# A change to a kernel

A Trainium2 kernel in raw Bass. Each change is traced through the code before it is run; then its result is given, and at the end why.

## The inputs

From the reference program:

~~~python
kernel_name = 'mk_conv_preact_d4_conv_nchw64_r2_c9aec5'
~~~

The reference program's inputs, by name, type and shape:

~~~text
x: float32 [4, 32, 96, 96]
L0_conv_w_qkv: float32 [96, 32]
L0_conv_rel_h: float32 [1, 14, 1, 4]
L0_conv_rel_w: float32 [1, 1, 14, 4]
L1_conv_W_ih: float32 [512, 32]
L1_conv_W_hh: float32 [512, 128]
L1_conv_b_ih: float32 [512]
L1_conv_b_hh: float32 [512]
L1_conv_W_lin: float32 [32, 128]
L1_conv_b_lin: float32 [32]
L2_conv_p_w: float32 [18, 32, 3, 3]
L2_conv_p_b: float32 [18]
L2_conv_m_w: float32 [9, 32, 3, 3]
L2_conv_m_b: float32 [9]
L2_conv_conv_w: float32 [32, 32, 3, 3]
L3_conv_M: float32 [8, 8]
~~~

## The kernel

This version passes the check below. Parts that the changes do not touch are left out, as marked.

~~~python
import itertools
from contextlib import ExitStack
import concourse.bass as bass
from concourse import mybir
F32 = mybir.dt.float32
BF16 = mybir.dt.bfloat16
I32 = mybir.dt.int32
U32 = mybir.dt.uint32
ALU = mybir.AluOpType
ACT = mybir.ActivationFunctionType
AX = mybir.AxisListType
P = 128
B, C, H, W = 4, 32, 96, 96
J = 4
R = H // J
# ... lines 16 to 18 left out
BLOCK = 8
# ... lines 20 to 22 left out
NB = 6
KEYS = WIN * WIN
HKEYS = KEYS // 2
QS = BLOCK * BLOCK
SCOLS = NB * BLOCK + 2 * HALO
NTERM = 6
ROWS = NTERM * 2 * D
NT = R // BLOCK
NG = 2 * NT
NU = NG * J
KR = 4
SLOTS = 3
PSLOTS = 4
K_TERMS = (slice(0, 3), slice(3, 5), slice(5, 6))
STORES = 6
HID = 128
CHUNKS = ((0, 8), (8, 24), (24, 48), (48, 96))
# ... lines 40 to 46 stand in the diff
NOFF = 2 * NTAP
NOUT = NOFF + NTAP
BLK = 32
NCOL = W // BLK
TROWS = R + 2
TABLE = TROWS * PADW * J
MROWS = 8
CH = MROWS * NCOL
NCH = R // MROWS
UNITS = R * NCOL
GUNITS = NCOL
NGRP = UNITS // GUNITS
GN = GUNITS * BLK
ADDS = 2
NADD = NGRP // ADDS
# ... lines 62 to 77 left out
    of = {"q": G + 2, "k": G + 2, "v": G + 1, "o": G - 1}[kind]
# ... lines 79 to 83 left out
def misc_order():
    order = []
    for G in range(2):
        order += [("k", G, i) for i in range(3)] + [("q", G, 0)]
        if G == 0:
            order += [("v", 0, i) for i in range(3)]
    order += [("max", 0, 0), ("max", 1, 0)]
    for U in range(NU):
        for s in range(3):
            if s == 2 and U + 2 < NU:
                order.append(("max", U + 2, 0))
            if use_at(U // J, U % J, s):
                order.append(use_at(U // J, U % J, s))
    return order + [("o", NG - 1, 0), ("o", NG - 1, 1)]
MISC = misc_order()
# ... lines 99 to 109 stand in the diff
        done = upto
    return due
def first_point(due, units):
    return next(i for i, n in enumerate(due) if n >= units)
def convolution_points(due):
    convolve_at, add_at = [], []
    for k in range(B * NGRP):
        at = first_point(due, GUNITS * (k + 1)) + 2
        if k % ADDS == 0 and k:
            at = max(at, add_at[-1] + 1)
        convolve_at.append(at)
        if k % ADDS == ADDS - 1:
            add_at.append(at + 2)
    return convolve_at, add_at
# ... lines 124 to 133 stand in the diff
    w_q, w_k, w_v, rel, head_mask, head_rows, ones_rows = l0
    w_ih, w_hh, b_ih, b_hh, w_lin, b_lin = l1
    conv_w, out_bias, pix_base, out_w, identity, quarter = l2
    m_left, m_right, same_block = l3
    tables = [nc.dram_tensor(f"sample_table{p}", [TABLE, 4 * C], F32, kind="Internal").ap() for p in range(B)]
    k_parts = nc.dram_tensor("k_parts", [2, P, NTERM, NB * KEYS], BF16, kind="Internal").ap()
    q_parts = nc.dram_tensor("q_parts", [2, P, NTERM, NB * 2 * QS], BF16, kind="Internal").ap()
    x_parts = nc.dram_tensor("x_parts", [2, P, 3, W, R], BF16, kind="Internal").ap()
    ctx = ExitStack()
    with ctx:
        def sb(name, shape, dt=F32, where=ctx):
            return where.enter_context(nc.sbuf_tensor(name, shape, dt))
        def sem(name):
            return ctx.enter_context(nc.semaphore(name))
        x = sb("x", [P, B, XR, W])
# ... lines 149 to 200 left out
        with ExitStack() as a1:
# ... lines 202 to 210 left out
            whh = sb("whh", [HID, 4 * HID], where=a1)
            wlin = sb("wlin", [HID, C], where=a1)
        with ExitStack() as a2:
            near = sb("near", [P, TROWS + 1, PADW + 1], where=a2)
            tab = sb("tab", [PADW, TROWS, J, 4 * C], where=a2)
            base = sb("base", [P, NCH, CH, NOFF], where=a2)
            cw = sb("cw", [P, NTAP, J * BLK], where=a2)
# ... lines 218 to 243 left out
        lin_ps = [bank[5][:, 0:LIN * R], bank[6][:, 0:LIN * R]]
        lin_joint = bank[5][:, 0:2 * LIN * R]
# ... lines 246 to 249 left out
        x_loaded = [[sem(f"x_loaded{p}{i}") for i in range(3)] for p in range(B)]
# ... lines 251 to 295 left out
        x_added = sem("x_added")
# ... lines 297 to 302 left out
        steps_in = sem("steps_in")
# ... lines 304 to 313 left out
        lin_added = [sem(f"lin_added{a}") for a in range(2)]
        halo_in = sem("halo_in")
        base_in = sem("base_in")
        taps_in = sem("taps_in")
# ... lines 318 to 325 left out
        raw_done = sem("raw_done")
        mask_done = sem("mask_done")
        chain = sem("chain")
# ... lines 329 to 353 left out
        def _(sp):
            def load_x(p):
                for i in range(3):
                    rows = slice((0, 11, 19)[i], (11, 19, XR)[i])
                    sp.dma_start(x[:, p, rows, :], x_in[p, :, rows, :]).then_inc(x_loaded[p][i], 16)
            def store_k(p, G, i):
                GG = NG * p + G
                sp.wait_ge(*((k_cast, 2 * GG + i + 1) if i < 2 else (k_split, GG + 1)))
                terms = K_TERMS[i]
                sp.dma_start(k_parts[G % 2, :, terms, :],
                             kp[:, i].rearrange("p b n -> p (b n)").unsqueeze(1).to_broadcast(
                                 [P, terms.stop - terms.start, NB * KEYS])).then_inc(parts_stored[G % 2], 16)
            def store_q(p, G):
                sp.wait_ge(q_split, NG * p + G + 1)
                for terms in K_TERMS:
                    sp.dma_start(q_parts[G % 2, :, terms, :],
                                 qp[:, 0:terms.stop - terms.start].rearrange("p i b s q -> p i (b s q)")).then_inc(parts_stored[G % 2], 16)
            def stacks_free(p, G):
                for j in range(KR):
                    wait(sp, stacked[j], 32 * (NG * p + G - 1))
            def load_stack(p, U):
                G, j = U // J, U % J
                sp.wait_ge(parts_stored[G % 2], 16 * STORES * (NG // 2 * p + G // 2 + 1))
                wait(sp, st_done, NB * (NU * p + U - KR + 1))
                for stack, parts in ((kst[0:ROWS, j].rearrange("p a k n -> p a (k n)"), k_parts),
                                     (qst[0:ROWS, j].rearrange("p a k s q -> p a (k s q)"), q_parts)):
                    sp.dma_start(stack, parts[G % 2, C * j:C * (j + 1)].rearrange("(g r) t n -> (r t) g n", r=2 * D)).then_inc(
                        stacked[j], 16)
            def place_maxima(p, U):
                sp.wait_ge(m_split, 2 * (NU * p + U + 1))
                for i in range(2):
# ... lines 385 to 391 stand in the diff
                    store_q(p, G)
                    for i in range(3):
                        store_k(p, G, i)
                    if G == 0:
                        for U in range(KR):
                            load_stack(p, U)
                for U in range(2):
                    place_maxima(p, U)
                for U in range(NU):
                    G, b = U // J, U % J
                    if b == 2 and G + 2 < NG:
                        stacks_free(p, G + 2)
                        store_q(p, G + 2)
                    if U + KR < NU:
                        load_stack(p, U + KR)
                    if U + 2 < NU:
                        place_maxima(p, U + 2)
                    if b == 2 and G + 2 < NG:
                        store_k(p, G + 2, 0)
                    if b == 3 and G + 2 < NG:
# ... lines 412 to 420 stand in the diff
                        sp.wait_ge(part_ready, n + 1)
                        sp.dma_start(x_parts[a, :, :, first:last, :], part[:, a, :, 0:last - first, :]).then_inc(parts_out, 16)
                        sp.wait_ge(parts_out, 16 * (n + 1))
                        for row, piece in enumerate((0, 1, 2, 0)):
                            sp.dma_start(xs[C * row:C * (row + 1), a, :, first:last, :].rearrange("c j t f -> c j (t f)"),
                                         x_parts[a, :, piece, first:last, :].rearrange("(j c) t f -> c j (t f)", j=J)).then_inc(
# ... lines 427 to 433 stand in the diff
                sp.dma_start(cw[:, :, :].rearrange("p t o -> p (t o)"), conv_w).then_inc(taps_in, 16)
                sp.dma_start(x[C:P, p, HALO - 1, :], x[0:P - C, p, HALO + R - 1, :]).then_inc(halo_in, 16)
                sp.dma_start(x[0:P - C, p, HALO + R, :], x[C:P, p, HALO, :]).then_inc(halo_in, 16)
                rows_of = tables[p].rearrange("(r s j) k -> s r (j k)", s=PADW, j=J)
                for a, b, low, high in TSTORES:
                    sp.wait_ge(tab_low, len(TURNS) * p + low)
                    sp.wait_ge(tab_high, (len(TURNS) - 1) * p + high)
                    sp.dma_start(rows_of[:, a:b, :], tab[:, a:b].rearrange("s r j k -> s r (j k)")).then_inc(tab_stored, 16)
            def store_rows(p):
                for r in range(NT):
                    sp.wait_ge(row_added, 2 * (NT * p + r + 1))
                    sp.dma_start(out[p, :, BS * r:BS * (r + 1), :], image(p)[:, BS * r:BS * (r + 1), :]).then_inc(out_stored, 16)
            for p in range(B):
# ... lines 447 to 458 stand in the diff
            prepare(3)
            store_rows(2)
            store_rows(3)
            sp.wait_ge(out_stored, 16 * NT * B)
        @block.gpsimd
        def _(pool):
            n = 0
            def then(ins):
                nonlocal n
                ins.then_inc(pool_step, 1)
                n += 1
                pool.wait_ge(pool_step, n)
            pool.memset(eps[:, :], GN_EPS).then_inc(fills_set, 1)
            pool.wait_ge(temps_in, 16 * TEMPS)
# ... lines 473 to 490 left out
            for p in range(B):
                pool.wait_ge(tab_stored, 16 * len(TSTORES) * (p + 1))
                for u in range(UNITS):
                    uu = UNITS * p + u
# ... lines 495 to 505 left out
        def _(act):
            gn_count = 0
            for dst, src in ((quart[:, :], quarter), (wk[:, :], w_k), (wq[:, :], w_q), (wv[:, :], w_v), (relb[:, :], rel),
                             (hmask[:, :], head_mask), (ident[:, :], identity)):
                act.dma_start(dst, src).then_inc(consts_in, 16)
            for dst, src in ((wih, w_ih), (bias_a[0:96], b_ih), (bias_b[0:96], b_hh), (ml, m_left), (mr, m_right), (same, same_block)):
                act.dma_start(dst, src).then_inc(temps_in, 16)
            for dst, src in ((hrows[:, :, :, :, :].rearrange("p b k s c -> p (b k s c)"), head_rows),
                             (blin[:, :], b_lin), (wout[:, :, :].rearrange("p t o -> p (t o)"), out_w), (obias[:, :], out_bias)):
                act.dma_start(dst, src).then_inc(later_in, 16)
# ... lines 516 to 524 left out
            def attention(p):
# ... lines 526 to 558 left out
                def read_v(G, i):
                    act.wait_ge(misc_done, NM * p + MISC_NUMBER["v", G, i] + 1)
                    if NG * p + G >= 2:
                        act.wait_ge(pv_done, NB * (NU * p + J * (G - 1)))
                    act.activation(v[:, G % 2, 4 * i:4 * i + 4, :, :, 0:D].rearrange("p t b h d -> p t (b h) d"),
                                   misc_ps[0:HKEYS, :].rearrange("p (t m d) -> p t m d", t=4, d=D), ACT.Copy).then_inc(v_ready, 1)
                def read_o(G, i):
                    GG = NG * p + G
                    act.wait_ge(misc_done, NM * p + MISC_NUMBER["o", G, i] + 1)
                    wait(act, x_added, 2 * (GG - 1) + i + 1)
                    act.activation(sums_in[:, i].rearrange("p k n -> p (k n)"), misc_ps[:, 0:NB * QS], ACT.Copy).then_inc(sums_in_done, 1)
                def exps(U, blk):
                    n = NB * (NU * p + U) + blk
                    act.wait_ge(st_done, n + 1)
                    wait(act, pv_done, n - PSLOTS + 1)
# ... lines 574 to 580 stand in the diff
                windows(0)
                read_q(0)
                cast_q(0, 0)
                cast_k(0, 0)
                cast_q(0, 1)
                cast_k(0, 1)
                for i in range(3):
                    read_v(0, i)
                read_q(1)
                cast_q(1, 0)
                cast_k(1, 0)
                cast_q(1, 1)
                cast_k(1, 1)
                for U in range(NU):
                    G, b = U // J, U % J
# ... lines 596 to 618 left out
            def lstm(pair):
                def cast_part(k, a, i):
                    n = 2 * (len(CHUNKS) * pair + k) + a
                    T = CHUNKS[k][1] - CHUNKS[k][0]
                    if i == 0:
                        act.wait_ge(y_ready, n + 1)
                    else:
                        act.wait_ge(y_rest, n + 1)
                    act.activation(part[:, a, i, 0:T], xn[:, a, 0:T], ACT.Copy).then_inc(part_cast, 1)
                for a in range(2):
                    normalise()
                for k in range(2):
                    for i in range(2):
                        for a in range(2):
                            cast_part(k, a, i)
                for t in range(W):
                    tt = W * pair + t
                    h = W * (t % 2)
                    if JOINT[pair]:
                        act.wait_ge(g_done[0], tt + 1)
                        wait(act, prods_done[0], tt)
                        act.activation(gc[:, :, 0, :], gates_all[:, 2 * h:2 * h + 2 * W].rearrange("p (a n) -> p a n", a=2), ACT.Tanh)
                        act.wait_ge(ifo_done[0], tt + 1)
                        wait(act, hid_done[0], tt)
                        act.activation(sig[:, :, :, :].rearrange("p a g n -> p g a n"),
                                       gates_all[:, 512:2048].rearrange("p (g m) -> p g m", g=3)[:, :, 2 * h:2 * h + 2 * W].rearrange(
                                           "p g (a n) -> p g a n", a=2), ACT.Sigmoid).then_inc(ifo_act[0], 1)
                        act.wait_ge(cell_done[0], tt + 1)
                        act.activation(tcell[:, :, :], gc[:, :, 1, :], ACT.Tanh).then_inc(tanh_done[0], 1)
                    for a in range(0 if JOINT[pair] else 2):
                        act.wait_ge(g_done[a], tt + 1)
                        wait(act, prods_done[a], tt)
                        act.activation(gc[:, a, 0, :], gates[a][:, h:h + W], ACT.Tanh)
                        act.wait_ge(ifo_done[a], tt + 1)
                        wait(act, hid_done[a], tt)
                        act.activation(sig[:, a, :, :], gates[a][:, GATE_I:GATE_I + 6 * W].rearrange("p (g n) -> p g n", g=3)[:, :, h:h + W],
                                       ACT.Sigmoid).then_inc(ifo_act[a], 1)
                        act.wait_ge(cell_done[a], tt + 1)
                        act.activation(tcell[:, a, :], gc[:, a, 1, :], ACT.Tanh).then_inc(tanh_done[a], 1)
                    for k, at in ((2, 2), (3, 10)):
                        if t in (at, at + 1, at + 2, at + 3):
                            cast_part(k, (t - at) % 2, (t - at) // 2)
            def prepare(p):
# ... lines 662 to 673 left out
                def offsets(m):
                    n = NCH * p + m
# ... lines 676 to 681 left out
                def masks(m):
                    n = NCH * p + m
# ... lines 684 to 697 left out
                for m in range(NCH):
                    offsets(m)
                    masks(m)
            def transform(p):
                def normed(r):
                    n = NT * p + r
                    wait(act, row_turned, n - 1)
                    rows = x[:, p, HALO + BS * r:HALO + BS * (r + 1), :].rearrange("p h (c w) -> p c h w", w=PAIR)
                    act.activation(xr[:, r % 2].rearrange("p c (h w) -> p c h w", w=PAIR), rows, ACT.Identity,
                                   bias=shift[:, p % 2, 3:4], scale=rstd[:, p % 2, 3:4]).then_inc(row_normed, 1)
                def evacuate(r):
                    n = NT * p + r
                    act.wait_ge(row_turned, n + 1)
                    wait(act, row_multiplied, n - 1)
                    for i, (a, b) in enumerate(HALVES):
                        act.activation(xt[:, r % 2, a:b, :], t_ps[i][:, 0:P * (b - a)].rearrange("p (c n) -> p c n", n=P),
                                       ACT.Copy).then_inc(turned_out, 1)
                normalise()
                act.wait_ge(tab_stored, 16 * len(TSTORES) * (3, 3, 4, 4)[p])
                for r in range(NT):
                    normed(r)
                for r in range(NT):
# ... lines 720 to 731 stand in the diff
            prepare(3)
            transform(2)
            transform(3)
        @block.vector
        def _(dve):
            gn_count = 0
            records_made = 0
            point_count = 0
            units_done = 0
            adds_done = 0
            def combine(p, kind, records):
                nonlocal gn_count
                i = gn_count
                par = p % 2
                dve.wait_ge(stats_done, records_made)
# ... lines 747 to 788 left out
            def point():
# ... lines 790 to 795 left out
                while adds_done < B * NADD and ADD_AT[adds_done] <= i:
                    add_rows(adds_done)
                    adds_done += 1
            def points(n):
                for i in range(n):
                    point()
            def attention(p):
# ... lines 803 to 837 left out
                def row_max(U, j):
                    f = NB * (NU * p + U) + j
# ... lines 840 to 842 left out
                def split_max(U):
                    UU = NU * p + U
# ... lines 845 to 847 left out
                    src = misc_ps[0:2 * NB, 0:P]
                    dve.tensor_scalar(mparts[:, U % 2, 0, :], src, -1.0, None, ALU.mult).then_inc(m_split, 1)
                    dve.wait_ge(m_split, 2 * UU + 1)
                    dve.scalar_tensor_tensor(out=mparts[:, U % 2, 1, :], in0=src, scalar=-1.0, in1=mparts[:, U % 2, 0, :],
                                             op0=ALU.mult, op1=ALU.subtract).then_inc(m_split, 1)
                def read_sums(U):
                    UU = NU * p + U
# ... lines 855 to 860 left out
                def add_attention(G, i):
                    n = 2 * (NG * p + G) + i
                    dve.wait_ge(sums_in_done, n + 1)
                    dve.reciprocal(sums_in[:, i, 1, :], sums_in[:, i, 1, :]).then_inc(recip_done, 1)
                    dve.wait_ge(recip_done, n + 1)
                    dve.tensor_tensor(sums_in[:, i, 0, :], sums_in[:, i, 0, :], sums_in[:, i, 1, :], ALU.mult).then_inc(quot_done, 1)
                    dve.wait_ge(quot_done, n + 1)
                    top = BLOCK * (G // 2)
                    rows = image(p)[:, top:top + BLOCK, NB * BLOCK * (G % 2):NB * BLOCK * (G % 2 + 1)].rearrange(
                        "p i (t b j) -> p t b i j", b=2, j=BLOCK)[:, :, i]
                    dve.tensor_tensor(rows, sums_in[:, i, 0, :].rearrange("p (t i j) -> p t i j", i=BLOCK, j=BLOCK), rows,
                                      ALU.add).then_inc(x_added, 1)
                    if G % 2 == 1 and i == 1:
                        dve.wait_ge(x_added, n + 1)
                        for k in range(2):
                            half = top + BLOCK // 2 * k
                            record(p, 1, 2 * (G // 2) + k, image(p)[:, half:half + BLOCK // 2, :].rearrange("p h w -> p (h w)"))
# ... lines 878 to 884 stand in the diff
                    dve.wait_ge(x_loaded[p][i // 2], 16)
                    record(p, 0, i, image(p)[:, 4 * i:4 * i + 4, :].rearrange("p h w -> p (h w)"))
                point()
                combine(p, 0, 6)
                dve.tensor_scalar(x[0:C, p, 0:HALO, :], x[0:C, p, 0:HALO, :], 0.0, mean[0:C, p % 2, 0:1],
                                  ALU.mult, ALU.add).then_inc(pads_mean, 1)
                dve.tensor_scalar(x[P - C:P, p, HALO + R:XR, :], x[P - C:P, p, HALO + R:XR, :], 0.0, mean[P - C:P, p % 2, 0:1],
                                  ALU.mult, ALU.add).then_inc(pads_mean, 1)
                dve.wait_ge(consts_in, 16 * 7)
                dve.wait_ge(pads_mean, 2 * (p + 1))
                for G in range(2):
                    load_strip(G)
                for i in range(3):
                    read_k(0, i)
                rest_q(0)
# ... lines 900 to 922 left out
                for U in range(NU):
                    G, b = U // J, U % J
                    for s in range(3):
# ... lines 926 to 929 left out
                        if ahead < NU:
                            for k in range(2):
                                row_max(ahead, (2 * s + 2 + k) % NB)
                        if s == 2 and U + 2 < NU:
# ... lines 934 to 954 left out
            def lstm(pair):
# ... lines 956 to 972 left out
                def add_linear(g, a):
                    n = W // LIN * pair + g
                    p = 2 * pair + a
                    dve.wait_ge(lin_done[a], n + 1)
                    cols = image(p)[:, :, LIN * g:LIN * (g + 1)]
                    dve.scalar_tensor_tensor(out=cols, in0=lin_ps[a].rearrange("p (t f) -> p f t", f=R), scalar=blin[:, 0:1],
                                             in1=cols, op0=ALU.add, op1=ALU.add).then_inc(lin_added[a], 1)
                    if g % 2 == 1:
                        dve.wait_ge(lin_added[a], n + 1)
                        k = g // 2
                        record(p, 2, k, image(p)[:, :, 2 * LIN * k:2 * LIN * (k + 1)])
                def add_linear_joint(g):
                    n = W // LIN * pair + g
                    dve.wait_ge(lin_done[0], n + 1)
                    for a in range(2):
                        cols = image(2 * pair + a)[:, :, LIN * g:LIN * (g + 1)]
                        dve.scalar_tensor_tensor(out=cols, in0=lin_joint[:, LIN * R * a:LIN * R * (a + 1)].rearrange("p (t f) -> p f t", f=R),
                                                 scalar=blin[:, 0:1], in1=cols, op0=ALU.add, op1=ALU.add).then_inc(lin_added[a], 1)
                    if g % 2 == 1:
                        k = g // 2
                        for a in range(2):
                            dve.wait_ge(lin_added[a], n + 1)
                            record(2 * pair + a, 2, k, image(2 * pair + a)[:, :, 2 * LIN * k:2 * LIN * (k + 1)])
# ... lines 996 to 1011 left out
                for t in range(W):
                    tt = W * pair + t
                    if JOINT[pair]:
# ... lines 1015 to 1022 left out
                    for a in range(0 if JOINT[pair] else 2):
# ... lines 1024 to 1031 left out
                    if t % LIN == 2 and t > LIN:
                        if JOINT[pair]:
                            add_linear_joint(t // LIN - 1)
                        for a in range(0 if JOINT[pair] else 2):
                            add_linear(t // LIN - 1, a)
# ... lines 1037 to 1045 left out
                if JOINT[pair]:
                    add_linear_joint(W // LIN - 1)
                for a in range(0 if JOINT[pair] else 2):
                    add_linear(W // LIN - 1, a)
            def prepare(p):
# ... lines 1051 to 1058 left out
                                        tab_high, 1)
                combine(p, 2, 6)
                dve.tensor_scalar(x[0:C, p, HALO - 1, :], x[0:C, p, HALO - 1, :], 0.0, mean[0:C, p % 2, 2:3],
                                  ALU.mult, ALU.add).then_inc(near_pads, 1)
                dve.tensor_scalar(x[P - C:P, p, HALO + R:HALO + R + 2, :], x[P - C:P, p, HALO + R:HALO + R + 2, :], 0.0,
                                  mean[P - C:P, p % 2, 2:3], ALU.mult, ALU.add).then_inc(near_pads, 1)
                dve.memset(near[:, :, 0:1], 0.0).then_inc(near_pads, 1)
                dve.memset(near[:, :, 1 + W:PADW + 1], 0.0).then_inc(near_pads, 1)
                wait(dve, tab_stored, 16 * len(TSTORES) * p)
                for n, i in enumerate(HIGH_ORDER):
                    high(i)
                    if n % 4 == 3:
                        point()
                point()
                for m in range(NCH):
# ... lines 1074 to 1081 stand in the diff
                def then(ins):
                    nonlocal k
                    ins.then_inc(chain, 1)
                    k += 1
                    dve.wait_ge(chain, k)
                rows, cols = flo[:, :, 0:NTAP], flo[:, :, NTAP:NOFF]
                part_of = gt[:, :, 0:NTAP]
                flat = gt[:, :, NTAP:NOFF]
                dve.wait_ge(off_out, 2 * n + 2)
                if m == 0:
                    dve.wait_ge(base_in, 16 * (p + 1))
                wait(dve, mask_done, n)
                dve.transpose(raw[:, :, :].rearrange("p u o -> p (u o)"), ot[:, :]).then_inc(raw_done, 1)
                dve.wait_ge(raw_done, n + 1)
                then(dve.tensor_tensor(pos[:, :, :], raw[:, :, 0:NOFF], base[:, m], ALU.add))
                then(dve.tensor_scalar(pos[:, :, :], pos[:, :, :], 0.0, float(PADW - 1), ALU.max, ALU.min))
                then(dve.tensor_copy(posi[:, :, :], pos[:, :, :]))
                then(dve.tensor_copy(flo[:, :, :], posi[:, :, :]))
                then(dve.tensor_tensor(gt[:, :, :], flo[:, :, :], pos[:, :, :], ALU.is_gt))
                then(dve.tensor_tensor(flo[:, :, :], flo[:, :, :], gt[:, :, :], ALU.subtract))
                then(dve.tensor_tensor(frac[:, :, :], pos[:, :, :], flo[:, :, :], ALU.subtract))
                then(dve.tensor_scalar(rest[:, :, :], frac[:, :, :], -1.0, 1.0, ALU.mult, ALU.add))
                then(dve.tensor_scalar(part_of, rows, float(R), None, ALU.is_ge))
                for j in range(2, J):
                    then(dve.scalar_tensor_tensor(out=part_of, in0=rows, scalar=float(R * j), in1=part_of, op0=ALU.is_ge, op1=ALU.add))
                then(dve.scalar_tensor_tensor(out=flat, in0=rows, scalar=float(PADW), in1=cols, op0=ALU.mult, op1=ALU.add))
                then(dve.tensor_scalar(flat, flat, float(J), None, ALU.mult))
                dve.scalar_tensor_tensor(out=index[:, n % SLOTS2], in0=part_of, scalar=float(1 - R * PADW * J), in1=flat,
                                         op0=ALU.mult, op1=ALU.add).then_inc(index_ready, 1)
# ... lines 1111 to 1119 left out
            def transform(p):
                def add(r):
                    n = NT * p + r
                    dve.wait_ge(row_multiplied, n + 1)
                    for i, (a, b) in enumerate(HALVES):
                        rows = image(p)[:, BS * r:BS * (r + 1), PAIR * a:PAIR * b].rearrange("p h (c w) -> p c h w", w=PAIR)
                        dve.wait_ge(row_normed, n + 1)
                        dve.tensor_tensor(rows, o_ps[i][:, 0:P * (b - a)].rearrange("p (c h w) -> p c h w", h=BS, w=PAIR), rows,
                                          ALU.add).then_inc(row_added, 1)
                combine(p, 3, NADD)
                for r in range(NT):
                    add(r)
                    if p < B - 1:
                        point()
                if p < B - 1:
# ... lines 1135 to 1148 stand in the diff
            points(REST[3])
            transform(2)
            points(REST[4])
            transform(3)
        @block.tensor
        def _(pe):
            gn_count = 0
            point_count = 0
            groups_done = 0
            def combine():
                nonlocal gn_count
                i = gn_count
                pe.wait_ge(gn_aggr, i + 1)
                pe.matmul(mean_ps, quart[:, :], mv[:, 0:1], start=True, stop=True).then_inc(gn_mean, 1)
                pe.wait_ge(gn_dev, i + 1)
# ... lines 1164 to 1174 left out
            def point():
# ... lines 1176 to 1178 left out
                while groups_done < B * NGRP and CONVOLVE_AT[groups_done] <= i:
                    convolve(groups_done)
                    groups_done += 1
            def points(n):
                for i in range(n):
                    point()
            def attention(p):
                def misc_free(n):
# ... lines 1187 to 1198 left out
                    if kind == "max":
                        pe.wait_ge(m_split, 2 * (NU * p + of) + 2)
                def project(kind, G, i):
# ... lines 1202 to 1209 left out
                    elif kind == "o":
                        pe.wait_ge(pv_read, NU * p + J * (G + 1))
# ... lines 1212 to 1231 left out
                def maxima(U):
                    misc_free(MISC_NUMBER["max", U, 0])
                    pe.wait_ge(s_read, NB * (NU * p + U + 1))
                    pe.transpose(misc_ps[0:2 * NB, 0:P], mx[:, U % 2].rearrange("p a k -> p (a k)"), ident[:, :]).then_inc(misc_done, 1)
                def fill(U, j):
                    UU = NU * p + U
# ... lines 1238 to 1247 left out
                def turned_scores(U, blk):
                    UU = NU * p + U
# ... lines 1250 to 1260 left out
                def sums(U, s):
                    UU = NU * p + U
# ... lines 1263 to 1279 left out
                pe.wait_ge(edges_zero, 2 * CLEARED[p])
# ... lines 1281 to 1288 left out
                pe.wait_ge(ones_in, 16 * CLEARED[p])
                pe.wait_ge(ones_set, CLEARED[p])
# ... lines 1291 to 1298 left out
                for U in range(NU):
                    G, b = U // J, U % J
                    for s in range(3):
                        point()
                        ahead = U + 2 + s // 2
                        if ahead < NU:
                            for k in range(2):
                                fill(ahead, (2 * s + 2 + k) % NB)
                        for k in range(2):
                            if s < 2:
                                turned_scores(U, 2 * (s + 1) + k)
                            elif U + 1 < NU:
                                turned_scores(U + 1, k)
                        if s == 2 and U + 2 < NU:
# ... lines 1313 to 1322 left out
            def lstm(pair):
# ... lines 1324 to 1340 left out
                def recurrence(a, t):
# ... lines 1342 to 1344 left out
                    for n, g in enumerate((2, 0, 1, 3)):
                        w = slice(HID * g, HID * (g + 1))
                        mm = pe.matmul(gate(a, n)[:, h:h + W], whh[:, w], hist[:, a, (t - 1) % HIST, :], start=False, stop=True,
# ... lines 1348 to 1368 left out
                def recurrence_joint(t):
                    tt = W * pair + t
                    pe.wait_ge(hid_done[0], tt)
                    for n, g in enumerate((2, 0, 1, 3)):
                        at = 512 * n + 2 * W * (t % 2)
                        mm = pe.matmul(gates_all[:, at:at + 2 * W], whh[:, HID * g:HID * (g + 1)], hist[:, :, (t - 1) % HIST, :],
# ... lines 1375 to 1379 left out
                def linear_joint(g):
                    for a in range(2):
                        wait(pe, lin_added[a], W // LIN * pair + g)
                    at = LIN * g % HIST
                    for j in range(J):
                        mm = pe.matmul(lin_joint[C * j:C * (j + 1), :], wlin[:, :], hist[:, :, at:at + LIN, R * j:R * (j + 1)],
                                       start=True, stop=True)
                    mm.then_inc(lin_done[0], 1)
                def linear(a, g):
                    wait(pe, lin_added[a], W // LIN * pair + g)
                    at = LIN * g % HIST
                    for j in range(J):
                        mm = pe.matmul(lin_ps[a][C * j:C * (j + 1), :], wlin[:, :], hist[:, a, at:at + LIN, R * j:R * (j + 1)],
                                       start=True, stop=True)
                    mm.then_inc(lin_done[a], 1)
                for a in range(2):
                    combine()
                if pair == 0:
# ... lines 1398 to 1404 stand in the diff
                        if t > 0:
                            recurrence_joint(t)
                        if t % LIN == 0 and t > 0:
                            linear_joint(t // LIN - 1)
                        if t % 2 == 1 and t + 1 < W:
                            inputs_joint(t + 1)
                        point()
                    pe.wait_ge(hid_done[0], W * (pair + 1))
                    linear_joint(W // LIN - 1)
                    return
                for a in range(2):
                    inputs(a, 0)
                for t in range(W):
                    for a in range(2):
                        if t > 0:
                            recurrence(a, t)
                        if t % LIN == 0 and t > 0:
                            linear(a, t // LIN - 1)
# ... lines 1423 to 1425 left out
                            inputs(0, t + 1)
                    point()
                for a in range(2):
                    pe.wait_ge(hid_done[a], W * (pair + 1))
                    linear(a, W // LIN - 1)
            def prepare(p):
                def turn(i):
                    pe.wait_ge(near_ready, 5 * p + min(i // 4 + 1, 3) if i < 12 else 5 * p + i - 8)
                    if i >= 4:
                        pe.wait_ge(tab_low, len(TURNS) * p + i - 3)
                        pe.wait_ge(tab_high, (len(TURNS) - 1) * p + HIGH_AT[i - 4])
                    for n, r in enumerate(TURNS[i]):
                        dst = turn_ps[i % 4][0:PADW, 2 * P * n:2 * P * (n + 1)].rearrange("p (j s c) -> p s j c", j=J, c=C)
                        for s in range(2):
                            mm = pe.transpose(dst[:, s], near[:, r, s:s + PADW], ident[:, :])
                    mm.then_inc(tab_turned, 1)
                def offsets(m):
                    n = NCH * p + m
                    if m == 0:
                        pe.wait_ge(taps_in, 16 * (p + 1))
                    for half in range(2):
                        wait(pe, off_out, 2 * (n - 1) + half + 1)
                        for tap in range(NTAP):
                            top = MROWS * m + MROWS // 2 * half + tap // 3
                            mm = pe.matmul(off_ps[half][:, 0:CH // 2 * BLK], cw[:, tap, :],
                                           near[:, top:top + MROWS // 2, tap % 3:tap % 3 + W], start=(tap == 0), stop=(tap == NTAP - 1))
                        mm.then_inc(off_done, 1)
                        point()
                combine()
                for i in range(len(TURNS)):
                    turn(i)
                    if i % 4 == 3:
                        point()
# ... lines 1459 to 1466 stand in the diff
                def turn(r):
                    n = NT * p + r
                    pe.wait_ge(row_normed, n + 1)
                    wait(pe, turned_out, 2 * n)
                    for c in range(NPAIR):
                        i = c // FIRST
                        mm = pe.transpose(t_ps[i][:, P * (c - FIRST * i):P * (c - FIRST * i + 1)], xr[:, r % 2, c, :], ident[:, :])
                    mm.then_inc(row_turned, 1)
                def multiply(r):
                    n = NT * p + r
                    pe.wait_ge(turned_out, 2 * n + 2)
                    wait(pe, row_added, 2 * n)
                    for c in range(NPAIR):
                        i = c // FIRST
                        mm = pe.matmul(o_ps[i][:, P * (c - FIRST * i):P * (c - FIRST * i + 1)], xt[:, r % 2, c, :], kron[:, :],
                                       start=True, stop=True)
                    mm.then_inc(row_multiplied, 1)
                combine()
                turn(0)
                for r in range(NT):
                    if r + 1 < NT:
                        turn(r + 1)
                    multiply(r)
                    if p < B - 1:
                        point()
                if p < B - 1:
                    point()
            pe.wait_ge(consts_in, 16 * 7)
            pe.wait_ge(later_in, 16 * 4)
# ... lines 1496 to 1509 stand in the diff
            points(REST[3])
            transform(2)
            points(REST[4])
            transform(3)
def kernel(**inputs):
    import numpy as np
    import concourse.bacc as bacc
    from concourse.bass_utils import run_bass_kernel_spmd
    a = {k: np.asarray(v) for k, v in inputs.items()}
    nc = bacc.Bacc("TRN2", target_bir_lowering=False, num_devices=1)
    arrays = {}
    def put(name, array):
        array = np.ascontiguousarray(array)
        arrays[name] = array
# ... lines 1524 to 1539 left out
    for b, pair, s in itertools.product(range(2), repeat=3):
# ... lines 1541 to 1552 left out
    l1 = [put("w_ih", np.tile(a["L1_conv_W_ih"].T, (4, 1))), put("w_hh", a["L1_conv_W_hh"].T),
          put("b_ih", bias_rows(a["L1_conv_b_ih"])), put("b_hh", bias_rows(a["L1_conv_b_hh"])),
          put("w_lin", a["L1_conv_W_lin"].T), put("b_lin", np.tile(a["L1_conv_b_lin"], J)[:, None])]
    conv_w = np.zeros((C, NTAP, BLK), np.float32)
    conv_w[:, :, 0:NOUT] = np.concatenate([a["L2_conv_p_w"], a["L2_conv_m_w"]]).transpose(1, 2, 3, 0).reshape(C, NTAP, NOUT)
# ... lines 1558 to 1560 left out
    base = np.zeros((P, R, NCOL, 2, NTAP), np.float32)
    base[:, :, :, 0, :] = 1 + (R * (p // BLK))[:, None, None, None] + np.arange(R)[:, None, None] + (tap // 3 - 1)
    base[:, :, :, 1, :] = 1 + (p % BLK)[:, None, None, None] + BLK * np.arange(NCOL)[:, None] + (tap % 3 - 1)
    out_w = a["L2_conv_conv_w"].transpose(1, 2, 3, 0).reshape(C, NTAP, C)
    l2 = [put("conv_w", diagonal(conv_w)), put("out_bias", bias.reshape(P, 1)), put("pix_base", base.reshape(P, -1)),
# ... lines 1566 to 1573 left out
    x_in = put("x_in", np.stack([padded[:, :, R * j:R * j + XR] for j in range(J)], axis=1).reshape(B, P, XR, W))
    out = nc.dram_tensor("out", [B, P, R, W], F32, kind="ExternalOutput").ap()
    network(nc, x_in, l0, l1, l2, l3, out)
    result = run_bass_kernel_spmd(nc, [arrays], core_ids=[0])
    return result.results[0]["out"].reshape(B, J, C, R, W).transpose(0, 2, 1, 3, 4).reshape(B, C, H, W)
~~~

## The check

Each version is built for the chip and then run in the instruction-level simulator with its race detector on. The run must end, and the outputs must be finite and agree with the reference within bounds. A version can fail by a data race, a semaphore race, a deadlock, NaN or inf, wrong values, a read of memory that it has not written, or a refusal by the build. The simulator fills memory that was never written with NaN and refuses most reads of bytes that still belong to an earlier tile.

## Change 1, to the kernel above

~~~diff
--- before.py
+++ after.py
@@ -40,7 +40,7 @@
 CHUNK = max(b - a for a, b in CHUNKS)
 LIN = 8
 GATE_I = 512 - 2 * W
-JOINT = (False, True)
+JOINT = (False, False)
 HIST = 16
 NTAP = 9
 PADW = W + 2
@@ -99,11 +99,18 @@
 NM = len(MISC)
 MISC_NUMBER = {use: n for n, use in enumerate(MISC)}
 def due_units():
-    stages = ((2 * (6 + 3 * NU) + W + PREP_POINTS, 0),
-              (6 + 3 * NU, 47), (PREP_POINTS, 55),
-              (6 + 3 * NU, 101), (W, 130), (PREP_POINTS, 138),
-              (REST[0], 138 + REST[0]), (NT + 1, 153), (NT + 1, 156), (TABLE_POINTS, 160), (2, 162), (REST[1], 162 + REST[1]), (2, 171),
-              (REST[2], 171 + REST[2]), (2, 196), (REST[3], 196 + REST[3]), (NT + 1, 230), (REST[4] - FLUSH, B * UNITS), (FLUSH, B * UNITS))
+    stages = [(B * (6 + 3 * NU) + 2 * W + PREP_POINTS, 0)]
+    for p in range(1, B):
+        stages.append((LEAD[p] + TABLE_POINTS, BEGIN[p]))
+        for m in range(NCH):
+            stages.append((2, CHUNK_AT[p][m]))
+            if m < NCH - 1:
+                stages.append((GAPS[p][m], CHUNK_AT[p][m] + GAPS[p][m]))
+        stages.append((REST[p], CHUNK_AT[p][-1] + REST[p]))
+        if p == 2:
+            stages += [(NT + 1, 153), (NT + 1, 156)]
+        if p == 3:
+            stages += [(NT + 1, 230), (58, B * UNITS), (FLUSH, B * UNITS)]
     due, done = [], 0
     for n, upto in stages:
         due += [done + (upto - done) * (i + 1) // n for i in range(n)]
@@ -124,10 +131,14 @@
 TABLE_POINTS = 4
 PREP_POINTS = TABLE_POINTS + 2 * NCH
 FLUSH = 8
-REST = (13, 7, 23, 30, 58 + FLUSH)
-TABLES_BEFORE = (0, 0, 1, 2)
-CLEARED = (1, 1, 2, 3)
-ATTENDED = (2, 3, 4, 4)
+LEAD = (0, 4, 0, 0)
+BEGIN = (0, 4, 80, 160)
+CHUNK_AT = ((), (6, 28, 52), (82, 100, 124), (162, 171, 196))
+GAPS = ((), (20, 22), (16, 22), (7, 23))
+REST = (0, 24, 26, 30, 58 + FLUSH)
+TABLES_BEFORE = (0, 0, 0, 0)
+CLEARED = (1, 1, 1, 1)
+ATTENDED = (4, 4, 4, 4)
 DUE = due_units()
 CONVOLVE_AT, ADD_AT = convolution_points(DUE)
 def network(nc, x_in, l0, l1, l2, l3, out):
@@ -385,7 +396,7 @@
                     sp.dma_start(qst[ROWS + i:ROWS + i + 1, U % KR], mparts[0:2 * NB, U % 2, i, :]).then_inc(m_placed[U % KR], 16)
             def attention(p):
                 wait(sp, tab_stored, 16 * len(TSTORES) * TABLES_BEFORE[p])
-                if p != 1:
+                if p == 0:
                     sp.dma_start(kst[ROWS:ROWS + 2].rearrange("p l a k n -> p (l a k n)"), ones_rows).then_inc(ones_in, 16)
                 for G in range(2):
                     stacks_free(p, G)
@@ -412,9 +423,10 @@
                         store_k(p, G + 2, 1)
                         store_k(p, G + 2, 2)
             def sequence_parts(pair):
-                sp.wait_ge(x_added, 4 * NG * (pair + 1))
-                for dst, src in ((whh[:, :], w_hh), (wlin[:, :], w_lin)):
-                    sp.dma_start(dst, src).then_inc(steps_in, 16)
+                if pair == 0:
+                    sp.wait_ge(x_added, 2 * NG * B)
+                    for dst, src in ((whh[:, :], w_hh), (wlin[:, :], w_lin)):
+                        sp.dma_start(dst, src).then_inc(steps_in, 16)
                 for k, (first, last) in enumerate(CHUNKS):
                     for a in range(2):
                         n = 2 * (len(CHUNKS) * pair + k) + a
@@ -427,7 +439,7 @@
                                              xs_in[k][a], 16)
             def prepare(p):
                 for a in range(2):
-                    sp.wait_ge(lin_added[a], W // LIN * (p // 2 + 1))
+                    sp.wait_ge(lin_added[a], 2 * (W // LIN))
                 wait(sp, tab_stored, 16 * len(TSTORES) * p)
                 sp.wait_ge(x_added, 2 * NG * ATTENDED[p])
                 sp.dma_start(base[:, :, :, :].rearrange("p m u n -> p (m u n)"), pix_base).then_inc(base_in, 16)
@@ -447,12 +459,12 @@
                 load_x(p)
             attention(0)
             attention(1)
+            attention(2)
+            attention(3)
             sequence_parts(0)
+            sequence_parts(1)
             prepare(0)
-            attention(2)
             prepare(1)
-            attention(3)
-            sequence_parts(1)
             prepare(2)
             store_rows(0)
             store_rows(1)
@@ -574,7 +586,7 @@
                     act.activation(pt[:, n % PSLOTS].rearrange("p a c n -> p (a c n)"), st_ps[n % SLOTS][0:HKEYS, :],
                                    ACT.Exp).then_inc(exp_done, 1)
                 normalise()
-                if p != 1:
+                if p == 0:
                     act.activation(v[:, :, :, :, :, D:D + 1].rearrange("p l t b h d -> p (l t b h) d"),
                                    ident[0:HKEYS, 0:1].unsqueeze(1).to_broadcast([HKEYS, 2 * NB * 2 * J * HEADS, 1]), ACT.Copy,
                                    scale=0.0, bias=1.0).then_inc(ones_set, 1)
@@ -720,12 +732,12 @@
                     evacuate(r)
             attention(0)
             attention(1)
+            attention(2)
+            attention(3)
             lstm(0)
+            lstm(1)
             prepare(0)
-            attention(2)
             prepare(1)
-            attention(3)
-            lstm(1)
             prepare(2)
             transform(0)
             transform(1)
@@ -878,7 +890,7 @@
                 if p == 0:
                     dve.memset(pv_ps[:, :], 0.0).then_inc(pv_zero, 1)
                 wait(dve, tab_stored, 16 * len(TSTORES) * TABLES_BEFORE[p])
-                if p != 1:
+                if p == 0:
                     dve.memset(strip[:, 0, :, 0:HALO], 0.0).then_inc(edges_zero, 1)
                     dve.memset(strip[:, 1, :, SCOLS - HALO:SCOLS], 0.0).then_inc(edges_zero, 1)
                 for i in range(6):
@@ -1074,8 +1086,8 @@
                     point()
                     pixel_math(p, m)
                     point()
-                    if p == B - 1 and m < NCH - 1:
-                        points(REST[1 + m])
+                    if p > 0 and m < NCH - 1:
+                        points(GAPS[p][m])
             def pixel_math(p, m):
                 n = NCH * p + m
                 k = n * MATH
@@ -1135,14 +1147,16 @@
                     point()
             attention(0)
             attention(1)
+            attention(2)
+            attention(3)
             lstm(0)
+            lstm(1)
             prepare(0)
-            attention(2)
+            points(LEAD[1])
             prepare(1)
-            attention(3)
-            lstm(1)
+            points(REST[1])
             prepare(2)
-            points(REST[0])
+            points(REST[2])
             transform(0)
             transform(1)
             prepare(3)
@@ -1398,7 +1412,7 @@
                     pe.wait_ge(weights_ready, 1)
                     pe.wait_ge(later_in, 16 * 4)
                 pe.wait_ge(bias_ones, pair + 1)
-                pe.wait_ge(steps_in, 32 * (pair + 1))
+                pe.wait_ge(steps_in, 32)
                 if JOINT[pair]:
                     inputs_joint(0)
                     for t in range(W):
@@ -1459,8 +1473,8 @@
                 point()
                 for m in range(NCH):
                     offsets(m)
-                    if p == B - 1 and m < NCH - 1:
-                        points(REST[1 + m])
+                    if p > 0 and m < NCH - 1:
+                        points(GAPS[p][m])
                 pe.wait_ge(tab_low, len(TURNS) * (p + 1))
                 pe.wait_ge(tab_high, (len(TURNS) - 1) * (p + 1))
             def transform(p):
@@ -1496,14 +1510,16 @@
             pe.wait_ge(pv_zero, 1)
             attention(0)
             attention(1)
+            attention(2)
+            attention(3)
             lstm(0)
+            lstm(1)
             prepare(0)
-            attention(2)
+            points(LEAD[1])
             prepare(1)
-            attention(3)
-            lstm(1)
+            points(REST[1])
             prepare(2)
-            points(REST[0])
+            points(REST[2])
             transform(0)
             transform(1)
             prepare(3)
~~~

### Trace

1. The hunks, in order.
- `JOINT` becomes `(False, False)`: pair 1 takes the per-`a` LSTM path (`gates[a]`, `lin_ps[a]`, semaphores `[0]` and `[1]`).
- `due_units` is rebuilt from `LEAD`, `BEGIN`, `CHUNK_AT`, `GAPS`, `REST`; it sets `DUE`, `CONVOLVE_AT`, `ADD_AT`.
- Constants: `TABLES_BEFORE` all 0, `CLEARED` all 1, `ATTENDED` all 4, `REST` re-indexed.
- SP `attention`: the `ones_rows` load into `kst` happens only at `p == 0`.
- SP `sequence_parts`: `whh`/`wlin` load once, after `x_added >= 2 * NG * B`.
- SP `prepare`: waits `lin_added[a] >= 2 * (W // LIN)`.
- SP, ACT, DVE, PE order: attention 0 to 3, lstm 0 and 1, prepare 0 to 2, transforms 0 and 1, prepare 3.
- ACT: the ones column of `v` is written only at `p == 0`.
- DVE: the `strip` edge memsets run only at `p == 0`.
- DVE and PE `prepare`: `points(GAPS[p][m])` for `p > 0`.
- PE `lstm`: waits `steps_in >= 32`.

2. Sizes. R = 24, NT = 3, NG = 6, NU = 24, NCH = 3, NCOL = 3, UNITS = 72, `B * UNITS` = 288, PREP_POINTS = 10, NGRP = 24, NADD = 12, `W // LIN` = 12.

3. Do the point counts match `DUE`?
- Executed: four attentions at `6 + 3 * NU` = 78 give 312, two LSTMs give 192, `prepare(0)` gives 10. Total 514, equal to the first stage.
- `points(4)` plus `prepare(1)`: 4 + 4 + 2 + 20 + 2 + 22 + 2 = 56, then `REST[1]` = 24. The stages are (8, 4), (2, 6), (20, 26), (2, 28), (22, 50), (2, 52), (24, 76), which sum to 80.
- p = 2: (4, 80), (2, 82), (16, 98), (2, 100), (22, 122), (2, 124), (26, 150), then (4, 153), (4, 156) for the two transforms.
- p = 3: (4, 160), (2, 162), (7, 169), (2, 171), (23, 194), (2, 196), (30, 226), (4, 230), (58, 288), (8, 288), with `REST[4]` = 66. This tail equals the passing one.
- DVE and PE make the same `points` calls. The joint PE path and the per-`a` PE path each call `point()` once per `t`. The DVE LSTM's `point()` is in left-out lines; the old table counted W for either path. Counts agree.

4. Is a unit due before its indices exist? A chunk holds CH = 24 units. The gather loop (495 to 505) and the start of `point()` (790 to 795) are left out.
- Image 0's indices and table stores are all issued in `prepare(0)`, before unit 0 is due.
- Chunk (1,0), units 72 to 95, is computed when due reaches 6. Chunk (1,1), from 96, at 28. Chunk (1,2), from 120, at 52.
- Chunk (2,0), from 144, at 82. Chunk (2,1), from 168, at 100. Chunk (2,2), from 192, at 124. Image 3, from 216, at 162.
Every producer of images 1 to 3 runs at least 54 units ahead, so no wait for indices blocks.

5. Is an index slot overwritten early? `index[:, n % SLOTS2]` is written in `pixel_math`; `SLOTS2` is not printed. The passing tail bounds it: chunk n = 9 is written near due 161, n = 10 near 170, n = 11 near 195. Chunks 5, 6, 7 end at units 144, 168, 192. The new points fall at n = 3 (due 5), n = 4 (27, chunk 0 ends at 24), n = 5 (51, chunk 1 ends at 48), n = 6 (81, 72), n = 7 (99, 96), n = 8 (123, 120). Each write of chunk n follows the consumption of chunk n − 4, the same distance as the tail.

6. Can `transform(0)` finish its statistics? `combine(p, 3, NADD)` needs image p's adds. At `transform(0)` due is 150 against 72; at `transform(1)` due is 153 against 144. The last group of image 1 needs 144 units, reached 6 points before the end of `REST[2]`; `+ 2` for the convolve and `+ 2` for the add land 2 points before that end. In the old table `REST[0]` ended at 151, so the margin is one point smaller. The `max(at, add_at[-1] + 1)` term costs nothing at one unit per point: two groups span 6 points, and an add falls 2 after the odd group, while the next even group falls 3 after it. In (4, 80) and (4, 160) the rate stays at one per point. No backlog builds.

7. Overlays. `whh`, `wlin` live in scope `a1`; `near`, `tab`, `base`, `cw` in `a2`, sharing bytes with attention buffers.
- Weights over attention data: `sp.wait_ge(x_added, 48)`. `x_added` rises once per `add_attention`, 2·NG = 12 per image, so 48 is all four images and is reachable before any LSTM work.
- `base`, `cw` over LSTM data: `lin_added[a] >= 24`, reached by twelve `add_linear` per pair over two pairs. The last linear waits `hid_done[a] >= W * (pair + 1)`, so the weights' readers are done.
- The weights survive from pair 0 to pair 1, since no attention or prepare now runs in between. `steps_in` reaches 32 once, from two DMAs, and 32 is the full count.
- The ones in `kst`, `v` and the `strip` edges survive four consecutive attentions. `edges_zero >= 2`, `ones_in >= 16`, `ones_set >= 1` match one write each.

8. New neighbour: attention 1 → 2 → 3 without a phase between. The guards are indexed by `p`: `stacked[j] >= 32 * (NG * p + G - 1)`, `st_done >= NB * (NU * p + U - KR + 1)`, `pv_done >= NB * (NU * p + J * (G - 1))`, `x_added >= 2 * (GG - 1) + i + 1`. At p = 2, G = 0 the first is 352; each `stacked[j]` gains 32 per group and has 384 after two images, so it is reachable and covers group 10, the last reader of `k_parts[0]`. `mean[:, p % 2, 0:1]` is reused at p = 2 a whole attention after p = 0, behind DVE's `x_added` chain.

9. New neighbour: lstm 0 → lstm 1, per-`a`.
- Counters `g_done[1]`, `hid_done[1]`, `lin_done[1]` continue from 96 and 12, and the waits use `tt = W * pair + t` and `W // LIN * pair + g`. Values match.
- SP's pair 1 lost its `x_added` wait and goes straight to `part_ready >= 9`, which DVE raises only after its lstm 0. The reload of `xs[..., 0:8, :]` must follow PE's pair-0 reads. DVE's last `add_linear` waits `lin_done[a] >= 12`, raised by PE's last matmul of pair 0, and MATMULs complete in program order by the Trainium skill, "TensorE: Matmul & The Clock Gate". That chain orders the reload.
- `x_parts[a, :, :, 48:96]` of pair 0 was read by DMAs that PE awaited through `xs_in`, so the same chain covers the rewrite.
- `part`, `xn` reuse at n = 8 (lines 956 to 972 are left out) is likely covered by the same chain, since SP awaited `parts_out` before the `xs` loads.
- ACT's first gate write waits `prods_done[a] >= 96` and `hid_done[a] >= 96`.

10. New neighbour: prepare 0 → 1 → 2. SP waits `tab_stored >= 16 * len(TSTORES) * p` before reloading `base` and `cw`. That shows table p − 1 was stored, but the table is stored before `offsets` and `pixel_math` run. `tab_stored` follows `tab_low`/`tab_high`, which follow PE's `turn`s. PE's `offsets(m)` read `cw` after those turns, and DVE's `pixel_math` reads `base[:, m]` later still.

11. Does any other line hold SP? In the passing order, `x_added >= 2 * NG * ATTENDED[p]` with ATTENDED = (2, 3, 4, 4) did it: `prepare(1)` waited for 36, raised by DVE in attention 2, after `pixel_math` of image 0. `prepare(2)` waited for `lin_added >= 24`. `prepare(3)` follows `store_rows(0)`, which waits on `row_added`. Now 48 and 24 are both met before `prepare(0)`. So SP's `prepare(1)` issues `dma_start(base..., pix_base)` and `dma_start(cw..., conv_w)` right after table 0 lands, with no wait on `off_done`, `index_ready` or `chain`. The hunk prints `prepare` from its first line to the `base` load, and the `cw` load follows directly; no guard is hidden. The rewritten bytes are identical, but the writes are unordered with PE's matmul reads of `cw[:, tap, :]` and DVE's read of `base[:, m]`.

12. The extra increments also reach `base_in` and `taps_in`. DVE's `base_in >= 16` could be met partly by the second DMA only if the first were unfinished. The first is issued before the table stores, and SP does not wait for `base_in` itself. The write conflict comes with the DMA itself.

13. Weighing. Point counts, overlays and the LSTM handover close. The reload of `base` and `cw` in `prepare(1)` lacks any ordering against image 0's readers on every schedule, and it recurs in `prepare(2)`. A semaphore ambiguity on `base_in` and `taps_in` would be the competing report. The forecast is a data race.

Verdict before the run: it fails with a data race (chance of passing: 7 in 100).

### Result

The version failed with a data race.

~~~text
RaceCondition: Single-core race (core 0)
READ(base) without proper synchronization with prior op WRITE(base) that updates base_in to 32, but this READ only waited on base_in >= 16. The prior op is SDMA packets on HWDGE queue of SP (qSPDynamicHW) engines 0,1,2,3,4,5,6,7,8,9,10,11,12,13,14,15 (#632 on engine 0).
Prior Instruction I-1202 :  SP DMACopy wait:S[x_added]>=48 out=[dt.float32@base_set:[[1296, 128], [1, 1296]]] in=[dt.float32@pix_base_set:[[1296, 128], [1, 1296]]] queue=qSPDynamicHW mode=Copy oob_is_err=True cce_op=AluOpType.bypass single_packet=False ant_dge_precooked=True  update:S[base_in]+=16
Current Instruction I-21645 : DVE TensorTensor wait:S[raw_done]>=1 out=[dt.float32@pos_set:[[432, 128], [1, 432]]] in=[dt.float32@raw_set:[[768, 128], [32, 24], [1, 18]], dt.float32@base_set:[[1296, 128], [1, 432]]] op=AluOpType.add  update:S[chain]++1
~~~

## Trying a fix

Step 11 found it: SP's I-1202, the second `base` load, takes `base_in` to 32 unordered with I-21645, which waited for 16. SP's `prepare(p)` must wait for image p − 1's last `index_ready`, raised after its `base` reads and, through `off_out`, its `cw` reads.

~~~diff
--- before.py
+++ after.py
@@ -442,4 +442,5 @@
                     sp.wait_ge(lin_added[a], 2 * (W // LIN))
                 wait(sp, tab_stored, 16 * len(TSTORES) * p)
+                wait(sp, index_ready, NCH * p)
                 sp.wait_ge(x_added, 2 * NG * ATTENDED[p])
                 sp.dma_start(base[:, :, :, :].rearrange("p m u n -> p (m u n)"), pix_base).then_inc(base_in, 16)
~~~

Each chunk raises `index_ready` once, so 3, 6 and 9 mark images 0, 1 and 2 as finished. Both reloads and their `base_in` and `taps_in` increments then follow the earlier readers and waits. Those chunks need only tables already issued, so no cycle appears. The main risk is hidden: if left-out record buffers alternate by image parity, the new phase order overwrites statistics before `combine` reads them. Passing remains likelier. Chance of passing: 74 in 100.

The patched version passed the check.

The pass confirms that waiting for `index_ready` orders the `base` reload behind the previous image's reads; the patched version was not run on a chip. The `cw` half rests partly on left-out lines, which must tie `off_out` to `off_done`, and no run tested it alone. The fault is cured and the new phase order kept. The two halo copies behind the wait are held too, so in `prepare(1)` and `prepare(2)` their overlap with image p − 1's `pixel_math` is given up.

## Why change 1 failed

A load that repeats per image has to follow the last read of its destination from the image before, and its increment of a shared count has to follow the reader's wait or the increments that this wait counted. Earlier, attention 2 stood between and its `x_added` supplied that order. The reload writes the same bytes, but the Trainium skill, "DMA: Bandwidth & Descriptors", warns that, while both are in flight, a later DMA's increments can meet an earlier one's wait; harm on a chip is unclear.

The trace in hindsight. The trace reached the real cause, and steps 10 and 11 decided it. Step 10 overstates one point: nothing printed makes the table stores finish before `offsets` and `pixel_math` run, and the race needs only that nothing orders the stores after them. Steps 4, 5, 8 and 9 leaned on left-out lines (the gather loop, `SLOTS2`, reuse guards). The patched version leaves those lines alone and passes, so the check finds no fault in the point counts, index slots, overlays or LSTM handover. Step 12's shared count on `base_in` needs no cure of its own: once the second load follows the reader, its increment follows the reader's wait. The message names only the `base` pair, so the `cw` race is likely but unreported.

To carry over. When phases are reordered so that two trips of one phase become adjacent, list each buffer reloaded per trip and find the wait that follows its last reader from the previous trip. A wait on a neighbouring phase's semaphore may have supplied that order, and may now be met before the first trip.
